# A change to a kernel

A Trainium2 kernel in raw Bass. Each change is traced through the code before it is run; then its result is given, and at the end why.

## The inputs

The reference program's inputs, by name, type and shape:

~~~text
x: float32 [1, 256, 512]
ctx_2048: float32 [1, 4096, 512]
L0_xattn_wq: float32 [512, 512]
L0_xattn_bq: float32 [512]
L0_xattn_wkv: float32 [1024, 512]
L0_xattn_bkv: float32 [1024]
L0_xattn_wp: float32 [512, 512]
L0_xattn_bp: float32 [512]
L0_attn_weight_qkv: float32 [3072, 512]
L0_attn_weight_proj: float32 [512, 2048]
L0_ffn_w_gate_up: float32 [4096, 512]
L0_ffn_w_down: float32 [512, 2048]
~~~

## The kernel

This version passes the check below. Parts that the changes do not touch are left out, as marked.

~~~python
from contextlib import ExitStack
import numpy as np
import concourse.bass as bass
from concourse import mybir
F32 = mybir.dt.float32
F32R = mybir.dt.float32r
BF16 = mybir.dt.bfloat16
ALU = mybir.AluOpType
ACT = mybir.ActivationFunctionType
AX = mybir.AxisListType
P = 128
N = 256
NT = N // P
D = 512
KT = D // P
M = 4096
H = 16
# ... lines 18 to 26 stand in the diff
CW = 4 * N
XSCALE = float(DH) ** -0.5
NKV = 4
QPG = 4
HD = 128
SSCALE = float(HD) ** -0.5
MASKED = -3.0e38
BLOCKS = NT * (NT + 1) // 2
MAGIC = 12582912.0
QMAX = 127.0
QMIN_SCALE = 1e-8
EPS = 1e-5
CTX0 = 2
NCTX = M // D
SK = CTX0 + NCTX
SV = SK + 1
SQ0 = SK + 2
FF0 = SQ0 + 2 * NKV
FF_UNITS = 4
NSTREAM = FF0 + 3 * FF_UNITS
class Order:
    def __init__(self, eng, sem):
        self.eng, self.sem, self.base, self.n, self.start = eng, sem, 0, 0, 0
# ... lines 50 to 58 left out
def positive(value):
    return not isinstance(value, int) or value > 0
def wait(eng, sem, value):
    if positive(value):
        eng.wait_ge(sem, value)
def perceiver(nc, x_in, stream, wq_in, wp_in, bias_cols, bias_rows, out):
    with ExitStack() as ctx:
        def sem(name):
            return ctx.enter_context(nc.semaphore(name))
        def sb(name, shape, dt, scope=None):
            return (scope or ctx).enter_context(nc.sbuf_tensor(name, shape, dt))
# ... lines 70 to 103 left out
        with ExitStack() as ab:
            v_all = sb("v_all", [P, H, MT, DH], F32, ab)
# ... lines 106 to 111 left out
                sx_row = sb("sx_row", [P, N], F32, prep)
                in_q = sb("in_q", [P, NT, D], BF16, prep)
                in_t = sb("in_t", [P, KT, N], BF16, prep)
                w_amax = sb("w_amax", [P, KT], F32, prep)
                w_inv = sb("w_inv", [P, KT], F32, prep)
                wq_s = sb("wq_s", [P, KT], F32, prep)
                wp_s = sb("wp_s", [P, KT], F32, prep)
            k_stack = [sb("k_stack0", [P, M], F32R, ab)]
            q_max = [sb("q_max0", [P, N], F32R, ab)]
            q_stack = [sb("q_stack0", [P, N], F32R, ab)]
            q_max.append(sb("q_max1", [P, N], F32R, ab))
            q_stack.append(sb("q_stack1", [P, N], F32R, ab))
            v_head = [sb("v_head0", [P, MT, DH], F32, ab)]
            with ExitStack() as a:
                wkv_h, wkv_l = [], []
                for i in range(2):
                    wkv_h.append(sb(f"wkv_h{i}", [P, KT, D], F32R, a))
                    wkv_l.append(sb(f"wkv_l{i}", [P, KT, D], F32R, a))
                kh_buf = sb("kh_buf", [P, KT, D], F32R, a)
                kl_buf = sb("kl_buf", [P, KT, D], F32R, a)
            with ExitStack() as b:
                k_stack.append(sb("k_stack1", [P, M], F32R, b))
# ... lines 134 to 139 stand in the diff
            h_ring.append(sb("h_ring2", [P, KT, D], F32R, cd))
            l_ring.append(sb("l_ring2", [P, KT, D], F32R, cd))
            xt_h = sb("xt_h", [P, KT, N], F32R, cd)
            xt_l = sb("xt_l", [P, KT, N], F32R, cd)
            out_q = sb("out_q", [P, NT, D], BF16, cd)
            out_t = sb("out_t", [P, KT, N], BF16, cd)
            with ExitStack() as c:
                mask = sb("mask", [P, P], F32, c)
                mask_r = sb("mask_r", [P, P], F32R, c)
                ident_r = sb("ident_r", [P, P], F32R, c)
                kt_h = sb("kt_h", [P, NKV, N], F32R, c)
                kt_l = sb("kt_l", [P, NKV, N], F32R, c)
                vs_h = sb("vs_h", [P, NT, NKV * HD], F32R, c)
                vs_l = sb("vs_l", [P, NT, NKV * HD], F32R, c)
                vg_h = sb("vg_h", [P, NT, HD], F32R, c)
                vg_l = sb("vg_l", [P, NT, HD], F32R, c)
                qt_h = sb("qt_h", [P, QPG, N], F32R, c)
                qt_l = sb("qt_l", [P, QPG, N], F32R, c)
                probs = sb("probs", [P, 2, BLOCKS * P], F32, c)
                pt_h = sb("pt_h", [P, 2, BLOCKS * P], F32R, c)
                pt_l = sb("pt_l", [P, 2, BLOCKS * P], F32R, c)
                ot_h = sb("ot_h", [P, QPG, N], F32R, c)
# ... lines 162 to 167 left out
        ps = ctx.enter_context(nc.psum_tensor("ps", [P, 8, 512], F32))
        def bank(i):
            return ps[:, i, :]
# ... lines 171 to 176 left out
        f_loaded = [sem(f"f_loaded{i}") for i in range(3)]
        h_ready, l_ready = sem("h_ready"), sem("l_ready")
        piece_loaded = [sem(f"piece_loaded{kt}") for kt in range(KT)]
        piece_h, piece_l, wv_loaded = sem("piece_h"), sem("piece_l"), sem("wv_loaded")
        x_loaded, rows_loaded, w_loaded = sem("x_loaded"), sem("rows_loaded"), [sem("w_loaded0"), sem("w_loaded1")]
        biases_loaded = sem("biases_loaded")
        w_used = sem("w_used")
        consts_ready = sem("consts_ready")
        pool_order, dve_order = sem("pool_order"), sem("dve_order")
        dve_order_b, dve_order_c = sem("dve_order_b"), sem("dve_order_c")
        var_ready, rstd_ready = sem("var_ready"), sem("rstd_ready")
        quant_ready, tr_done, tr_evac = sem("quant_ready"), sem("tr_done"), sem("tr_evac")
        diag_ready, row_done, row_evac = sem("diag_ready"), sem("row_done"), sem("row_evac")
        q_done, qh_ready, ql_ready = sem("q_done"), sem("qh_ready"), sem("ql_ready")
        q_stored = sem("q_stored")
        v_done, v_evac = sem("v_done"), sem("v_evac")
        k_done, kh_evac, kl_evac = sem("k_done"), sem("kh_evac"), sem("kl_evac")
        k_stored = [sem(f"k_stored{g}") for g in range(KT)]
        ks_loaded = [[sem(f"ks_loaded{i}_{half}") for half in range(2)] for i in range(2)]
        qm_loaded = [sem(f"qm_loaded{i}") for i in range(2)]
        qs_loaded = [sem(f"qs_loaded{i}") for i in range(2)]
        k0_loaded = sem("k0_loaded")
# ... lines 199 to 204 stand in the diff
        ot_evac, merge_done, o_done = sem("ot_evac"), sem("merge_done"), sem("o_done")
        proj_done = sem("proj_done")
        xhat_ready, xt_done, xth_ready, xtl_ready = sem("xhat_ready"), sem("xt_done"), sem("xth_ready"), sem("xtl_ready")
        mask_ready = sem("mask_ready")
        lin_done, linh_ready, linl_ready = sem("lin_done"), sem("linh_ready"), sem("linl_ready")
        sc_done, bias_ready, inv_ready = sem("sc_done"), sem("bias_ready"), sem("inv_ready")
        mask_rounded = sem("mask_rounded")
        pe_ready, pn_ready = sem("pe_ready"), sem("pn_ready")
        pt_done, pth_ready, ptl_ready = sem("pt_done"), sem("pth_ready"), sem("ptl_ready")
        vg_ready, av_done, oth_ready, otl_ready = sem("vg_ready"), sem("av_done"), sem("oth_ready"), sem("otl_ready")
        pp_done = sem("pp_done")
        gu_done, gate_ready, hid_ready = sem("gu_done"), sem("gate_ready"), sem("hid_ready")
        hth_ready, htl_ready = sem("hth_ready"), sem("htl_ready")
        down_done, down_added, out_stored = sem("down_done"), sem("down_added"), sem("out_stored")
        block = ctx.enter_context(nc.Block())
        def slot(s):
            return s % 2 if s < FF0 else (s - FF0 + 2) % 3
        def uses(s):
            return sum(slot(r) == slot(s) for r in range(CTX0 + 1, s + 1))
        def load(sp, s, which):
            sp.dma_start(f_ring[which][:], stream[s]).then_inc(f_loaded[which], 16)
        def high(act, s, which, loads):
# ... lines 227 to 234 left out
        def key_bank(c, g):
            return bank(g if isinstance(c, int) and c == 0 else g % 2)
        def value_bank(c, mt):
            return bank((4 if isinstance(c, int) and c == 0 else 2) + mt % 2)
# ... lines 239 to 259 left out
        def quantize(order, values, biggest, scale, inverse, tiles):
# ... lines 261 to 263 left out
            for t in range(tiles):
                order.step(nc.vector.tensor_scalar(values[:, t, :], values[:, t, :], inverse[:, t:t + 1],
                                                   MAGIC, ALU.mult, ALU.add))
            order.step(nc.vector.tensor_scalar(values, values, MAGIC, QMAX, ALU.subtract, ALU.min))
        def scales(order, biggest, scale, inverse):
            order.step(nc.vector.tensor_scalar(scale, biggest, 1.0 / QMAX, QMIN_SCALE, ALU.mult, ALU.max))
            order.step(nc.vector.reciprocal(inverse, scale))
        def quantize_tokens(order, values, tok_q, heads_maxima=None):
            order.step(nc.vector.tensor_reduce(amax[:], values[:] if heads_maxima is None else heads_maxima[:],
                                               axis=AX.X, op=ALU.max, apply_absolute_value=True))
            scales(order, amax[:], tok_s[:], tok_inv[:])
            for t in range(NT):
                order.step(nc.vector.tensor_scalar(values[:, t, :], values[:, t, :], tok_inv[:, t:t + 1],
                                                   MAGIC, ALU.mult, ALU.add))
                order.step(nc.vector.tensor_scalar(values[:, t, :], values[:, t, :], MAGIC, QMAX,
                                                   ALU.subtract, ALU.min))
                nc.vector.tensor_scalar_max(tok_q[:, t, :], values[:, t, :], -QMAX).then_inc(quant_ready, 1)
        def transpose_tokens(t, tok_q):
            to = bank(4 + t).bitcast(BF16).rearrange("p (k n) -> p k n", n=P)
            for kt in range(KT):
                last = nc.tensor.transpose(to[:, kt, :], tok_q[:, t, kt * P:(kt + 1) * P], ident_b[:])
            return last
# ... lines 286 to 294 stand in the diff
            return isinstance(u, int) and u == FF_UNITS - 1
        def needs_third(u):
            return not isinstance(u, int) or u + 2 < FF_UNITS
        @block.sync
        def _(sp):
            for kt in range(KT):
                sp.dma_start(wkv_raw[:, 0, kt, :], stream[0][:, kt, :]).then_inc(piece_loaded[kt], 16)
                sp.dma_start(f_ring[0][:, kt, :], stream[CTX0][:, kt, :]).then_inc(piece_loaded[kt], 16)
            sp.dma_start(wkv_raw[:, 1], stream[1]).then_inc(wv_loaded, 16)
            load(sp, CTX0 + 1, 1)
            sp.wait_ge(l_ready, CTX0)
            load(sp, CTX0 + 2, 0)
            def load_wp(half):
                sp.wait_ge(w_used, half + 1)
                sp.dma_start((o_all, w_raw)[half][:], wp_in.rearrange("(o p) i -> p o i", p=P)[
                    :, 2 * half:2 * half + 2, :]).then_inc(w_loaded[half], 16)
            def store_q():
                for g in range(KT):
                    sp.wait_ge(qh_ready, g + 1)
                    sp.dma_start(qh_dram[g * P:(g + 1) * P, :], qh_buf[:, g, :]).then_inc(q_stored, 16)
                    sp.wait_ge(ql_ready, g + 1)
                    sp.dma_start(ql_dram[g * P:(g + 1) * P, :], ql_buf[:, g, :]).then_inc(q_stored, 16)
# ... lines 317 to 329 left out
            def context_chunk(i, k):
                c = 2 * i + k
                last = isinstance(i, int) and c == NCTX - 1
                if k == 0 and not (isinstance(i, int) and i == 0):
                    load_k0(i - 1)
                for g in range(KT):
                    if k == 1 and g == 0 and not (isinstance(i, int) and i == 0):
# ... lines 337 to 343 left out
                    if isinstance(i, int) and c == 1 and g < 2:
# ... lines 345 to 372 left out
            def load_head_after(h, p):
                if not (isinstance(h, int) and h == 0):
# ... lines 375 to 383 left out
            with sp.Fori(0, H // 2 - 2) as i:
                load_head_after(2 * i + 1, 1)
                load_head_after(2 * i + 2, 0)
            load_head_after(H - 3, 1)
            sp.wait_ge(pv_done, 8 * (H - 2))
            load_v(1, H - 1)
# ... lines 390 to 395 left out
            sp.wait_ge(o_done, NT * H)
# ... lines 397 to 408 left out
        @block.gpsimd
        def _(pool):
            order = Order(pool, pool_order)
            def inverse_roots(nth):
                for t in range(NT):
                    pool.wait_ge(var_ready, NT * nth + t + 1)
                    nc.gpsimd.tensor_tensor(rstd[:, t:t + 1], var_eps[:, t:t + 1], minus_half[:, t:t + 1],
                                            ALU.pow).then_inc(rstd_ready, 1)
            order.step(nc.gpsimd.memset(minus_half[:], -0.5))
            for tile in (ident, ident_b):
                order.step(nc.gpsimd.memset(tile[:], 0.0))
            nc.gpsimd.memset(ones[:], 1.0).then_inc(consts_ready, 1)
            for tile in (ident, ident_b):
                nc.gpsimd.affine_select(out=tile[:], in_=tile[:], compare_op=ALU.not_equal, fill=1.0, base=0,
                                        pattern=[[-1, P]], channel_multiplier=1).then_inc(consts_ready, 1)
            nc.gpsimd.memset(ones_col[:], 1.0).then_inc(ones_set, 1)
            inverse_roots(0)
            pool.wait_ge(ql_ready, KT)
            pool.wait_ge(ones_set, 1)
            nc.gpsimd.memset(k_stack[0][SPLIT_ROWS:P, :].bitcast(F32), 1.0).then_inc(ones_set, 1)
            pool.wait_ge(k_done, KT * NCTX)
            pool.wait_ge(ones_set, 2)
# ... lines 431 to 443 stand in the diff
                sum_chunks(h, h)
            with pool.Fori(1, H // 2 - 1) as i:
                sum_chunks(2 * i, 0)
                sum_chunks(2 * i + 1, 1)
            sum_chunks(H - 2, 0)
            pool.wait_ge(o_done, NT * H)
            order.step(nc.gpsimd.memset(mask[:], 0.0))
            nc.gpsimd.affine_select(out=mask[:], in_=mask[:], compare_op=ALU.is_ge, fill=MASKED, base=0,
                                    pattern=[[-1, P]], channel_multiplier=1).then_inc(mask_ready, 1)
            inverse_roots(1)
            pool.wait_ge(linl_ready, 4)
            def copy_group(g):
                wait(pool, av_done, 4 * g)
                nc.gpsimd.tensor_copy(vg_h[:], vs_h[:, :, bass.ts(g, HD)].bitcast(F32)).then_inc(vg_ready, 1)
                nc.gpsimd.tensor_copy(vg_l[:], vs_l[:, :, bass.ts(g, HD)].bitcast(F32)).then_inc(vg_ready, 1)
            def low_part(s, w):
                pool.wait_ge(h_ready, s + 1)
                nc.gpsimd.tensor_tensor(l_ring[w][:], f_ring[w][:], h_ring[w][:].bitcast(F32),
                                        ALU.subtract).then_inc(l_ready, 1)
            copy_group(0)
            with pool.Fori(0, NKV - 1) as g:
                low_part(2 * g + SQ0 + 2, 0)
# ... lines 466 to 470 left out
        def _(act):
# ... lines 472 to 495 left out
            def context_chunk(i, k):
                c = 2 * i + k
                first, second = (isinstance(i, int) and c == n for n in range(2))
# ... lines 499 to 504 left out
                for g in range(KT):
                    act.wait_ge(k_done, 4 * c + g + 1)
                    wait(act, k_stored[g], 32 * c)
# ... lines 508 to 512 left out
                    evacuate_tokens(0, in_t)
                    evacuate_transposed(3, (5, 6), wq_t)
                for mt in range(4):
                    if second and mt == 3:
                        evacuate_transposed(4, (7, 4), wp_t)
                    act.wait_ge(v_done, 4 * c + mt + 1)
                    nc.scalar.copy(v_all[:, :, 4 * c + mt, :],
                                   value_bank(c, mt).rearrange("p (h d) -> p h d", d=DH)).then_inc(v_evac, 1)
                if second:
                    act.wait_ge(row_done, 1)
                    nc.scalar.copy(swp_row[:], bank(5)).then_inc(row_evac, 1)
                    act.wait_ge(row_done, 2)
                    nc.scalar.copy(sx_row[:], bank(6)[:, 0:N]).then_inc(row_evac, 1)
            context_chunk(0, 0)
            context_chunk(0, 1)
            with act.Fori(1, NCTX // 2) as i:
                context_chunk(i, 0)
                context_chunk(i, 1)
            def evacuate_output(h):
                act.wait_ge(sums_used, h + 1)
                nc.scalar.copy(o_t[:], bank(7)).then_inc(ot_evac, 1)
            def maximum_row(h, p):
                act.wait_ge(mrow_done, h + 1)
# ... lines 536 to 548 stand in the diff
            exponentials(0, first=True)
            maximum_row(1, 1)
            with act.Fori(0, H // 2 - 1) as i:
                exponentials(2 * i + 1)
                maximum_row(2 * i + 2, 0)
                exponentials(2 * i + 2)
                maximum_row(2 * i + 3, 1)
            exponentials(H - 1)
            evacuate_output(H - 1)
            evacuate_tokens(4, out_t)
            high(act, SV, 1, uses(SV))
            def normalized_high(nth):
                for u in range(2):
                    act.wait_ge(xt_done, 2 * nth + u + 1)
                    nc.scalar.copy(xt_h[:, 2 * u:2 * u + 2, :].rearrange("p k n -> p (k n)"),
                                   bank(6 + u)).then_inc(xth_ready, 1)
            def flat(ap):
                return ap.rearrange("p a n -> p (a n)")
            normalized_high(0)
            for u in range(2):
                act.wait_ge(lin_done, 1 + u)
                nc.scalar.copy(flat(kt_h[:, 2 * u:2 * u + 2, :]), bank(4 + u)).then_inc(linh_ready, 1)
            high(act, SQ0, 0, uses(SQ0))
# ... lines 572 to 581 left out
            def exponential(j, g):
                wait(act, pt_done, 4 * g + j - 1)
# ... lines 584 to 593 left out
            def group(g):
                first, more = isinstance(g, int) and g == 0, not is_last(g)
                def transposed_high(j):
                    act.wait_ge(pt_done, 4 * g + j + 1)
                    wait(act, av_done, 4 * g + j - 1)
# ... lines 599 to 617 left out
                wait(act, pp_done, NT * g)
# ... lines 619 to 662 left out
            def silu(u, v):
                act.wait_ge(gu_done, 4 * u + 2 * v + 1)
                wait(act, hid_ready, 2 * u + v - 1)
                nc.scalar.activation(gate[:, v, :], bank(v), ACT.Silu).then_inc(gate_ready, 1)
            def hidden_high(u, v):
                act.wait_ge(hid_ready, 2 * u + v + 1)
                if v == 0:
                    wait(act, down_done, NT * u)
# ... lines 671 to 693 left out
        def _(dve):
# ... lines 695 to 717 left out
            def split_queries():
                dve.wait_ge(row_evac, 2)
                for g in range(KT):
# ... lines 721 to 725 left out
                    nc.vector.tensor_scalar(qh_buf[:, g, :].bitcast(F32R), q_f, biases[:, g:g + 1], None,
                                            ALU.add).then_inc(qh_ready, 1)
                    dve.wait_ge(qh_ready, g + 1)
                    nc.vector.scalar_tensor_tensor(out=ql_buf[:, g, :].bitcast(F32R), in0=q_f, scalar=biases[:, g:g + 1],
                                                   in1=qh_buf[:, g, :], op0=ALU.add,
                                                   op1=ALU.subtract).then_inc(ql_ready, 1)
                    dve.wait_ge(ql_ready, g + 1)
            def k_low(c, g):
                dve.wait_ge(kh_evac, 4 * c + g + 1)
                nc.vector.scalar_tensor_tensor(out=kl_buf[:, g, :], in0=key_bank(c, g),
                                               scalar=biases[:, KT + g:KT + g + 1],
                                               in1=kh_buf[:, g, :].bitcast(F32), op0=ALU.add,
# ... lines 738 to 760 left out
            for t in range(NT):
                order.step(nc.vector.tensor_tensor(x_cur[:, t, :], x_cur[:, t, :], bp_row[:], ALU.add))
            weight_and_token_rows()
            split_queries()
            def first_maxima(first, last, mc0=0):
                for j in range(first, last):
                    dve.wait_ge(max_done, 2 * mc0 + j + 1)
                    nc.vector.reduce_max(m_part[:, mc0 + j // NT, j % NT:j % NT + 1], bank(4 + j % 2),
                                         AX.X).then_inc(max_read, 1)
            def chunk_maxima(h, first, last):
                for j in range(first, last):
                    dve.wait_ge(max_done, 16 * h + j + 1)
                    nc.vector.reduce_max(m_part[:, j // NT, j % NT:j % NT + 1], maximum_bank(j),
                                         AX.X).then_inc(max_read, 1)
# ... lines 775 to 787 left out
            def negate_maximum(h):
                dve.wait_ge(max_read, 16 * h + 16)
                order.step(nc.vector.tensor_reduce(neg_m[:], m_part[:].rearrange("p c t -> p t c"), axis=AX.X,
                                                   op=ALU.max, negate=True))
                order.step(nc.vector.tensor_reduce(neg_hl[:, :, 0].bitcast(F32R),
                                                   m_part[:].rearrange("p c t -> p t c"), axis=AX.X, op=ALU.max,
                                                   negate=True))
                for t in range(NT):
                    nc.vector.tensor_scalar(neg_hl[:, t, 1:2], neg_m[:, t:t + 1], neg_hl[:, t, 0:1], None,
                                            ALU.subtract).then_inc(negm_ready, 1)
            def normalize_output(h):
                dve.wait_ge(merge_done, h + 1)
                groups = merge_bank().rearrange("p (u g d) -> p u d g", u=2 * NT, d=DH)
                added = merge_bank()[:, N:N + NT * DH].rearrange("p (t d) -> p t d", t=NT)
                order.step(nc.vector.tensor_reduce(den[:], groups[:, NT:2 * NT, 0, :], axis=AX.X, op=ALU.add))
                order.step(nc.vector.tensor_reduce(added, groups[:, 0:NT, :, :], axis=AX.X, op=ALU.add))
                order.step(nc.vector.reciprocal(r_den[:], den[:]))
                for t in range(NT):
                    nc.vector.scalar_tensor_tensor(out=o_all[:, t, bass.ts(h, DH)], in0=added[:, t, :],
                                                   scalar=r_den[:, t:t + 1], in1=bv_row[:, bass.ts(h, DH)],
                                                   op0=ALU.mult, op1=ALU.add).then_inc(o_done, 1)
            def output_maximum(part, first, last):
                dve.wait_ge(o_done, NT * last)
                order.step(nc.vector.tensor_reduce(a_part[:, :, part], o_all[:, :, first * DH:last * DH], axis=AX.X,
# ... lines 812 to 825 stand in the diff
                head(2 * i + 1)
                head(2 * i + 2)
                order.leave(4, H // 2 - 2)
            head(H - 3)
            head(H - 2, after=False)
# ... lines 831 to 842 stand in the diff
            output_maximum(1, H - 2, H - 1)
            for n in range(2, NSUMS):
                add_last(n)
            normalize_output(H - 1)
            output_maximum(2, H - 1, H)
            quantize_tokens(order, o_all, out_q, a_part)
            for t in range(NT):
                dve.wait_ge(proj_done, t + 1)
                order.step(nc.vector.scalar_tensor_tensor(out=x_hat[:, t, :], in0=bank(t), scalar=tok_s[:, t:t + 1],
                                                          in1=swp_row[:], op0=ALU.mult, op1=ALU.mult))
                order.step(nc.vector.tensor_tensor(x_cur[:, t, :], x_cur[:, t, :], x_hat[:, t, :], ALU.add))
                row_statistics(order, t)
            normalize_rows(dve, 1)
            def flat(ap):
                return ap.rearrange("p a n -> p (a n)")
            def low_of(to, whole, high_part, done):
                nc.vector.tensor_tensor(to, whole, high_part.bitcast(F32), ALU.subtract).then_inc(done, 1)
            def normalized_low(nth):
                for u in range(2):
                    dve.wait_ge(xth_ready, 2 * nth + u + 1)
                    low_of(flat(xt_l[:, 2 * u:2 * u + 2, :]), bank(6 + u), flat(xt_h[:, 2 * u:2 * u + 2, :]),
                           xtl_ready)
# ... lines 865 to 889 left out
            def invert(j, g):
                dve.wait_ge(pe_ready, 8 * g + 2 * j + 2)
                wait(dve, pn_ready, 8 * g + 2 * j - 2)
                nc.vector.reciprocal(s_inv[:, j % 2, :], s_sum[:, j % 2, :]).then_inc(inv_ready, 1)
            def group(g):
                first, more = isinstance(g, int) and g == 0, not is_last(g)
# ... lines 896 to 937 left out
            for t in range(NT):
                dve.wait_ge(pp_done, NT * (NKV - 1) + t + 1)
                order.step(nc.vector.tensor_tensor(x_cur[:, t, :], x_cur[:, t, :], bank(6 + t), ALU.add))
# ... lines 941 to 972 left out
            for t in range(NT):
                dve.wait_ge(down_done, NT * (FF_UNITS - 1) + t + 1)
                nc.vector.tensor_tensor(x_cur[:, t, :], x_cur[:, t, :], bank(4 + t), ALU.add).then_inc(down_added, 1)
        @block.tensor
        def _(pe):
# ... lines 978 to 1004 left out
            def project_queries():
                pe.wait_ge(diag_ready, KT)
                nc.tensor.matmul(bank(5), ones[:], diag[:].rearrange("p a n -> p (a n)"), start=True,
                                 stop=True).then_inc(row_done, 1)
                pe.wait_ge(diag_ready, KT + NT)
                nc.tensor.matmul(bank(6)[:, 0:N], ones[:], diag[:, 0:NT, :].rearrange("p a n -> p (a n)"),
                                 start=True, stop=True).then_inc(row_done, 1)
                pe.wait_ge(tr_evac, 6)
                for g in range(KT):
                    to = bank(7 if g < 2 else 4)[:, (g % 2) * N:(g % 2 + 1) * N]
                    for kt in range(KT):
                        last = nc.tensor.matmul(to, wq_t[:, kt, at128(g)], in_t[:, kt, :], start=kt == 0,
                                                stop=kt == KT - 1)
                    if g % 2 == 1:
                        last.then_inc(q_done, 1)
            def first_maximum_tile(j, k_at, read):
                wait(pe, max_read, read)
                nc.tensor.matmul(bank(4 + j % 2), q_max[0][0:SPLIT_ROWS, at128(j % NT)],
                                 k_stack[0][0:SPLIT_ROWS, k_at], start=True, stop=True).then_inc(max_done, 1)
            def maxima(h, p, loads, first, last):
                for j in range(first, last):
                    if j == 0:
                        pe.wait_ge(qm_loaded[p], 48 * loads)
# ... lines 1028 to 1040 stand in the diff
            def context_chunk(i, k):
                c = 2 * i + k
                first, second, last_one = (isinstance(i, int) and c == n for n in (0, 1, NCTX - 1))
                if not first:
                    split_chunk(c + CTX0)
                def key_block(g, kt):
                    return three_pass(key_bank(c, g), wkv_h[0][:, kt, at128(g)], wkv_l[0][:, kt, at128(g)],
                                      h_ring[k][:, kt, :], l_ring[k][:, kt, :], kt == 0, kt == KT - 1)
                if first:
                    for kt in range(KT):
                        wait_piece(pe, kt, piece_h, h_ready, 2)
                        wait_piece(pe, kt, piece_l, l_ready, 2)
                        for g in range(KT):
                            last = key_block(g, kt)
                            if kt == KT - 1:
                                last.then_inc(k_done, 1)
                else:
                    for g in range(KT):
                        wait(pe, kl_evac, 4 * c + g - 1)
                        for kt in range(KT):
                            last = key_block(g, kt)
                        last.then_inc(k_done, 1)
                if first:
# ... lines 1064 to 1067 left out
                for mt in range(4):
                    if second and mt == 3:
                        transpose_wp()
                    wait(pe, v_evac, 4 * c + mt - 1)
# ... lines 1072 to 1077 left out
                            pe.wait_ge(qm_loaded[0], 48)
                            pe.wait_ge(k0_loaded, 48 * i)
                            pe.wait_ge(ql_ready, KT)
                        first_maximum_tile(mt, bass.ts(2 * i - 2 + mt // NT, D), 0 if mt < 2 else 4 * i - 5 + mt)
                    if last_one and mt in (1, 2):
                        pe.wait_ge(k0_loaded, 48 * 4)
                        for j in (10 + 2 * mt, 11 + 2 * mt):
                            first_maximum_tile(j, slice(j // NT * D, (j // NT + 1) * D), j - 1)
                    if last_one and mt == 3:
                        maxima(1, 1, 1, 0, 2)
                if k == 1 and not second:
                    pe.wait_ge(max_read, 4 * i)
                if second:
                    project_queries()
            pe.wait_ge(consts_ready, 3)
            keep_busy(10, 7)
            context_chunk(0, 0)
            context_chunk(0, 1)
            with nc.tensor.Fori(1, NCTX // 2 - 1) as i:
                context_chunk(i, 0)
                context_chunk(i, 1)
            context_chunk(NCTX // 2 - 1, 0)
# ... lines 1100 to 1106 stand in the diff
                last.then_inc(mrow_done, 1)
# ... lines 1108 to 1114 stand in the diff
            def scores(h, p, loads, c):
                if c == 0:
                    pe.wait_ge(mrow_ready, h + 1)
                    pe.wait_ge(qs_loaded[p], 48 * loads)
                if isinstance(h, int) and 8 * h + c == 1:
                    pe.wait_ge(v_evac, MT)
                wait(pe, exp_done, 8 * h + c - 1)
                for k in range(4):
                    last = nc.tensor.matmul(ps[:, 2 * (c % 2) + k // 2, (k % 2) * N:(k % 2 + 1) * N],
                                            k_stack[p][0:SPLIT_ROWS + MAX_ROWS, at128(4 * c + k)],
                                            q_stack[p][0:SPLIT_ROWS + MAX_ROWS, :], start=True, stop=True)
                last.then_inc(s_done, 1)
            def values(h, p, loads, c):
                pe.wait_ge(exp_done, 8 * h + c + 1)
                if c == 0:
                    pe.wait_ge(vh_loaded[p], 16 * loads)
                    wait(pe, ot_evac, h)
# ... lines 1132 to 1138 stand in the diff
                pe.wait_ge(sums_done, NSUMS * h + NSUMS)
                denominators(p_sum[:, p, :]).then_inc(sums_used, 1)
            def denominators(probabilities):
                for k in range(4):
                    last = nc.tensor.matmul(bank(7)[k * DH:(k + 1) * DH, N:2 * N], ones_col[:],
                                            probabilities[:, k * N:(k + 1) * N], start=False, stop=False,
                                            skip_group_check=True)
                return last
            def head(h, p, loads, next_loads, after_loads, first=False):
                def next_maxima(start, end):
                    maxima(h + 1, 1 - p, next_loads, start, end)
                def score(c):
# ... lines 1151 to 1181 stand in the diff
                if after_loads is not None:
                    maxima(h + 2, p, after_loads, 2, 3)
            def last_head(h, p, loads):
                for i in range(4):
                    scores(h, p, loads, 2 * i)
                    scores(h, p, loads, 2 * i + 1)
                    if i == 0:
                        summed_denominators(h - 1, 1 - p)
                    if i == 2:
                        merge(h - 1, last_two=True)
                    if i > 0:
                        values(h, p, loads, 2 * i - 2)
                        values(h, p, loads, 2 * i - 1)
                for c in (CHUNKS - 2, CHUNKS - 1):
                    values(h, p, loads, c)
                summed_denominators(h, p)
            maximum_rows(0)
            pe.wait_ge(ones_set, 3)
            maxima(1, 1, 1, 2, 3)
            head(0, 0, 1, 1, 2, first=True)
            with nc.tensor.Fori(0, H // 2 - 2) as i:
                head(2 * i + 1, 1, i + 1, i + 2, i + 2)
                head(2 * i + 2, 0, i + 2, i + 2, i + 3)
# ... lines 1205 to 1211 stand in the diff
                keep_busy(2 if t else 10, 3)
                pe.wait_ge(quant_ready, NT + t + 1)
                transpose_tokens(t, out_q).then_inc(tr_done, 1)
            keep_busy(2, 3)
            for t in range(NT):
                pe.wait_ge(tr_evac, 7 + t)
                for kt in range(KT):
                    last = nc.tensor.matmul(bank(t), out_t[:, kt, at128(t)], wp_t[:, kt, :], start=kt == 0,
                                            stop=kt == KT - 1)
                last.then_inc(proj_done, 1)
            def transpose_normalized(nth):
                keep_busy(16 if nth == 1 else 10, 3)
                for t in range(NT):
                    pe.wait_ge(xhat_ready, NT * nth + t + 1)
                    for kt in range(KT):
                        last = nc.tensor.transpose(
                            bank(6 + kt // 2)[:, (kt % 2) * N + t * P:(kt % 2) * N + (t + 1) * P],
                            x_hat[:, t, at128(kt)], ident[:])
                        if t == NT - 1 and kt % 2 == 1:
                            last.then_inc(xt_done, 1)
                keep_busy(3, 3)
            def project_to_columns(w, u, to, after_norm=None):
                for v in range(2):
                    whole = to[:, v * N:(v + 1) * N]
                    if after_norm is not None and v == 0:
                        for kt in range(KT):
                            if kt % 2 == 0:
                                pe.wait_ge(xth_ready, 2 * after_norm + kt // 2 + 1)
                            for part in (h_ring, l_ring):
                                nc.tensor.matmul(whole, part[w][:, kt, at128(2 * u)], xt_h[:, kt, :],
                                                 start=kt == 0 and part is h_ring, stop=False)
# ... lines 1243 to 1268 left out
            def scores(j, g):
                pe.wait_ge(linl_ready, 2 * g + 5 + j // 2)
                wait(pe, pe_ready, 8 * g + 2 * j - 2)
                if isinstance(g, int) and g == 0 and j == 0:
# ... lines 1273 to 1280 left out
            def group(g):
                first, more = isinstance(g, int) and g == 0, not is_last(g)
# ... lines 1283 to 1287 left out
                def transpose_probs(j):
                    pe.wait_ge(pn_ready, 8 * g + 2 * j + 2)
                    wait(pe, ptl_ready, 4 * g + j)
# ... lines 1291 to 1294 left out
                def values(j):
                    pe.wait_ge(ptl_ready, 4 * g + j + 1)
                    wait(pe, otl_ready, 4 * g + j)
# ... lines 1298 to 1363 left out
            def gate_and_up(u, v, s, w, after_norm=None):
                split_chunk(s)
                wait(pe, hid_ready, 2 * u + v - 1)
                for q in range(2):
                    project_to_columns(w, q, bank(2 * q + v), after_norm if q == 0 else None).then_inc(gu_done, 1)
            def unit(u):
# ... lines 1370 to 1374 left out
                for half in range(2):
                    pe.wait_ge(htl_ready, 2 * u + half + 1)
                    for t in range(NT):
                        for kt in (2 * half, 2 * half + 1):
                            last = three_pass(bank(4 + t), ht_h[:, kt, at128(t)], ht_l[:, kt, at128(t)],
                                              h_ring[w][:, kt, :], l_ring[w][:, kt, :],
                                              isinstance(u, int) and u == 0 and kt == 0,
# ... lines 1382 to 1437 left out
~~~

## The check

Each version is built for the chip and then run in the instruction-level simulator with its race detector on. The run must end, and the outputs must be finite and agree with the reference within bounds. A version can fail by a data race, a semaphore race, a deadlock, NaN or inf, wrong values, a read of memory that it has not written, or a refusal by the build. The simulator fills memory that was never written with NaN and refuses most reads of bytes that still belong to an earlier tile.

## Change 1, to the kernel above

~~~diff
--- before.py
+++ after.py
@@ -18,9 +18,10 @@
 DH = D // H
 HPG = P // DH
 SPLIT_ROWS = 3 * DH
-SUM_CHUNKS = (0, 1, 2, 4, 5, 6)
+SUM_CHUNKS = (0, 1, 3, 4, 5, 6)
+IN_SUM = SUM_CHUNKS + (2,)
 NSUMS = len(SUM_CHUNKS) - 1
-SUMS_BEFORE = (-2, -1, 0, None, 1, 1, 2, None)
+SUMS_BEFORE = (-2, -1, 0, None, 1, 1, None, None)
 MAX_ROWS = 2
 MT = M // P
 CHUNKS = MT // 4
@@ -134,6 +135,7 @@
                 p_ring = sb("p_ring", [P, 4, CW], F32, b)
                 v_head.append(sb("v_head1", [P, MT, DH], F32, b))
                 p_sum = sb("p_sum", [P, 2, CW], F32, b)
+                p_pair = sb("p_pair", [P, CW], F32, b)
                 o_t = sb("o_t", [P, 2 * N], F32, b)
         with ExitStack() as cd:
             f_ring.append(sb("f_ring2", [P, KT, D], F32, cd))
@@ -199,6 +201,7 @@
         ones_set = sem("ones_set")
         vh_loaded = [sem(f"vh_loaded{i}") for i in range(2)]
         sums_done, sums_used = sem("sums_done"), sem("sums_used")
+        pair_done = sem("pair_done")
         max_done, max_read = sem("max_done"), sem("max_read")
         negm_ready, mrow_done, mrow_ready = sem("negm_ready"), sem("mrow_done"), sem("mrow_ready")
         s_done, exp_done, pv_done = sem("s_done"), sem("exp_done"), sem("pv_done")
@@ -286,9 +289,9 @@
         def maximum_row_bank():
             return bank(5)[SPLIT_ROWS:SPLIT_ROWS + MAX_ROWS, 0:N]
         def merge_bank():
-            return bank(5)
+            return bank(6)
         def maximum_bank(j):
-            return bank((6, 4, 6)[j] if j < 3 else 4 + j % 3)
+            return bank((5, 4, 6)[j] if j < 3 else 4 + j % 3)
         def is_last(g):
             return isinstance(g, int) and g == NKV - 1
         def is_last_unit(u):
@@ -431,13 +434,17 @@
             nc.gpsimd.memset(k_stack[1][SPLIT_ROWS:P, :].bitcast(F32), 1.0).then_inc(ones_set, 1)
             def sum_chunks(h, p):
                 for n, c in enumerate(SUM_CHUNKS[1:]):
-                    pool.wait_ge(exp_done, 8 * h + c + 1)
+                    if c == 3:
+                        pool.wait_ge(pair_done, h + 1)
+                    else:
+                        pool.wait_ge(exp_done, 8 * h + c + 1)
                     if n == 0:
                         wait(pool, sums_used, h - 1)
                     else:
                         pool.wait_ge(sums_done, NSUMS * h + n)
                     nc.gpsimd.tensor_tensor(p_sum[:, p, :], p_ring[:, 0, :] if n == 0 else p_sum[:, p, :],
-                                            p_ring[:, c % 4, :], ALU.add).then_inc(sums_done, 1)
+                                            p_pair[:] if c == 3 else p_ring[:, c % 4, :],
+                                            ALU.add).then_inc(sums_done, 1)
             for g in range(KT):
                 pool.wait_ge(k_stored[g], 32 * NCTX)
             for h in range(2):
@@ -536,13 +543,15 @@
                 nc.scalar.copy(q_stack[p][SPLIT_ROWS:SPLIT_ROWS + MAX_ROWS, :], maximum_row_bank()).then_inc(mrow_ready, 1)
             def exponentials(h, first=False):
                 for c in range(CHUNKS):
-                    if c == 2 and not first:
+                    if c == 3 and not first:
                         evacuate_output(h - 1)
                     act.wait_ge(s_done, 8 * h + c + 1)
                     wait(act, pv_done, 8 * h + c - 3)
                     summed = SUMS_BEFORE[c]
                     if summed is not None:
                         wait(act, sums_done, NSUMS * h + summed)
+                    elif c >= 6:
+                        act.wait_ge(pair_done, h + 1)
                     nc.scalar.activation(p_ring[:, c % 4, :], ps[:, 2 * (c % 2):2 * (c % 2) + 2, :].rearrange(
                         "p b n -> p (b n)"), ACT.Exp, scale=XSCALE).then_inc(exp_done, 1)
             maximum_row(0, 0)
@@ -812,14 +821,22 @@
                                                    op=ALU.max, apply_absolute_value=True))
             negate_maximum(0)
             chunk_maxima(1, 0, 3)
+            def add_pair(h):
+                dve.wait_ge(exp_done, 8 * h + 4)
+                wait(dve, sums_done, NSUMS * (h - 1) + 2)
+                nc.vector.tensor_tensor(p_pair[:], p_ring[:, 2, :], p_ring[:, 3, :], ALU.add).then_inc(pair_done, 1)
             def head(h, after=True):
                 first = isinstance(h, int) and h == 0
-                chunk_maxima(h + 1, 3, 16)
+                chunk_maxima(h + 1, 3, 11)
+                add_pair(h)
+                chunk_maxima(h + 1, 11, 16)
                 negate_maximum(h + 1)
+                if after:
+                    chunk_maxima(h + 2, 0, 1)
                 if not first:
                     normalize_output(h - 1)
                 if after:
-                    chunk_maxima(h + 2, 0, 3)
+                    chunk_maxima(h + 2, 1, 3)
             head(0)
             with dve.Fori(0, H // 2 - 2) as i:
                 order.enter(4, i, 10)
@@ -831,12 +848,17 @@
             output_maximum(0, 0, H - 2)
             def add_last(n):
                 h, c = H - 1, SUM_CHUNKS[n + 1]
-                dve.wait_ge(exp_done, 8 * h + c + 1)
+                if c == 3:
+                    add_pair(h)
+                    dve.wait_ge(pair_done, h + 1)
+                else:
+                    dve.wait_ge(exp_done, 8 * h + c + 1)
                 if n == 0:
                     dve.wait_ge(sums_used, h - 1)
                 dve.wait_ge(sums_done, NSUMS * h + n)
                 nc.vector.tensor_tensor(p_sum[:, 1, :], p_ring[:, 0, :] if n == 0 else p_sum[:, 1, :],
-                                        p_ring[:, c % 4, :], ALU.add).then_inc(sums_done, 1)
+                                        p_pair[:] if c == 3 else p_ring[:, c % 4, :],
+                                        ALU.add).then_inc(sums_done, 1)
             add_last(0)
             add_last(1)
             normalize_output(H - 2)
@@ -1028,13 +1050,15 @@
                     if j % 8 == 0:
                         pe.wait_ge(ks_loaded[p][j // 8], 48 * (loads - 1 + p))
                     if j == 0:
-                        pe.wait_ge(max_read, 16 * h - 1)
+                        pe.wait_ge(max_read, 16 * h if isinstance(h, int) and h == 1 else 16 * h - 2)
                     elif j == 1:
                         pe.wait_ge(max_read, 16 * h)
+                    elif j == 2:
+                        wait(pe, o_done, NT * (h - 2))
                     elif j == 4:
                         pe.wait_ge(mrow_ready, h)
                     else:
-                        pe.wait_ge(max_read, 16 * h + (j - 1 if j in (2, 3) else j - 2))
+                        pe.wait_ge(max_read, 16 * h + (j - 1 if j == 3 else j - 2))
                     nc.tensor.matmul(maximum_bank(j), q_max[p][0:SPLIT_ROWS, at128(j % NT)],
                                      k_stack[p][0:SPLIT_ROWS, j // NT * D:(j // NT + 1) * D],
                                      start=True, stop=True).then_inc(max_done, 1)
@@ -1100,7 +1124,8 @@
             context_chunk(NCTX // 2 - 1, 1)
             def maximum_rows(h):
                 pe.wait_ge(negm_ready, NT * h + NT)
-                wait(pe, o_done, NT * (h - 1))
+                if not (isinstance(h, int) and h == H - 1):
+                    pe.wait_ge(max_read, 16 * h + 17)
                 for t in range(NT):
                     last = nc.tensor.matmul(maximum_row_bank()[:, at128(t)], neg_hl[:, t, :], ident[:],
                                             start=True, stop=True)
@@ -1108,7 +1133,9 @@
             def merge(h, last_two=False):
                 pe.wait_ge(ot_evac, h + 1)
                 if not last_two:
-                    pe.wait_ge(max_read, 16 * (h + 2) + 14)
+                    pe.wait_ge(max_read, 16 * (h + 2) + 15)
+                else:
+                    pe.wait_ge(o_done, NT * h)
                 for t in range(2 * NT):
                     last = nc.tensor.transpose(merge_bank()[:, at128(t)], o_t[:, at128(t)], ident[:])
                 last.then_inc(merge_done, 1)
@@ -1132,7 +1159,7 @@
                 for k in range(4):
                     last = nc.tensor.matmul(bank(7)[k * DH:(k + 1) * DH, 0:N], v_head[p][:, 4 * c + k, :],
                                             p_ring[:, c % 4, k * N:(k + 1) * N], start=c == 0, stop=c == CHUNKS - 1)
-                if c not in SUM_CHUNKS:
+                if c not in IN_SUM:
                     last = denominators(p_ring[:, c % 4, :])
                 last.then_inc(pv_done, 1)
             def summed_denominators(h, p):
@@ -1151,31 +1178,34 @@
                     scores(h, p, loads, c)
                 def value(c):
                     values(h, p, loads, c)
-                next_maxima(3, 4)
                 score(0)
-                next_maxima(4, 5)
+                next_maxima(3, 5)
                 score(1)
                 next_maxima(5, 7)
+                score(2)
+                next_maxima(7, 8)
+                score(3)
+                next_maxima(8, 10)
                 if not first:
                     summed_denominators(h - 1, 1 - p)
-                next_maxima(7, 8)
-                score(2)
-                score(3)
-                next_maxima(8, 11)
-                for c in range(3):
+                next_maxima(10, 11)
+                score(4)
+                next_maxima(11, 12)
+                score(5)
+                next_maxima(12, 14)
+                for c in range(4):
                     value(c)
-                next_maxima(11, 12)
-                score(4)
-                next_maxima(12, 14)
-                score(5)
-                next_maxima(14, 16)
+                next_maxima(14, 15)
                 score(6)
+                next_maxima(15, 16)
+                if after_loads is not None:
+                    maxima(h + 2, p, after_loads, 0, 1)
+                score(7)
                 if not first:
                     merge(h - 1)
-                score(7)
                 if after_loads is not None:
-                    maxima(h + 2, p, after_loads, 0, 2)
-                for c in range(3, 7):
+                    maxima(h + 2, p, after_loads, 1, 2)
+                for c in range(4, 7):
                     value(c)
                 maximum_rows(h + 1)
                 value(7)
@@ -1205,7 +1235,6 @@
             head(H - 3, 1, H // 2 - 1, H // 2, H // 2)
             head(H - 2, 0, H // 2, H // 2, None)
             last_head(H - 1, 1, H // 2)
-            pe.wait_ge(o_done, NT * (H - 1))
             keep_busy(2, 3)
             merge(H - 1, last_two=True)
             for t in range(NT):
~~~

### Trace

1. Hunks in order.
 - Constants: the sum takes chunks 0,1,3,4,5,6; `IN_SUM` adds 2; `NSUMS` stays 5; `SUMS_BEFORE[6]` becomes None.
 - SBUF `p_pair` [128,1024] F32, 4096 B per partition, scope b. Semaphore `pair_done`.
 - Banks: merge moves 5 to 6; maxima tile j=0 moves 6 to 5.
 - Pool: for c=3 it waits `pair_done` and adds `p_pair`.
 - ScalarE: `evacuate_output` moves to c=3; chunks 6 and 7 wait `pair_done`.
 - VectorE: new `add_pair`, and the maxima reads are split around it and around normalization.
 - `add_last`: pair form for c=3.
 - TensorE: new waits in maxima, `maximum_rows` and `merge`; fewer denominators; a new head order; one `o_done` wait removed before the tail.

2. Is each chunk summed once? Pool n=0 takes 0+1, n=1 the pair 2+3, then 4, 5, 6. Chunk 7 is the only c outside `IN_SUM`, so TensorE adds it directly. All eight are counted once, and NSUMS = 6-1 = 5 agrees.

3. Ring reuse, slot c%4. For head h:
 - c=0 overwrites old chunk 4, whose sum is n=2 of h-1: 5(h-1)+3 = 5h-2, matching -2.
 - c=1: old chunk 5, 5h-1. c=2: old chunk 6, 5h.
 - c=3: old chunk 7, covered by `pv_done` 8h.
 - c=4 and c=5 overwrite 0 and 1, wait 5h+1.
 - c=6 and c=7 overwrite 2 and 3: `act.wait_ge(pair_done, h + 1)`, with `pv_done` 8h+3 and 8h+4.
 All readers are covered.

4. `p_pair`: VectorE writes after `exp_done` 8h+4, so chunks 2 and 3 are written. Could it overwrite a pair Pool still reads? `wait(dve, sums_done, NSUMS * (h - 1) + 2)` is Pool's n=1 of the previous head. At h=0 the value is -3 and the helper skips it; at h=1 it is 2. The first read follows `pair_done` 1. Both engines may access SBUF, and the shapes are [128,1024] throughout. `order.enter(4, i, 10)`: two negate steps and three normalize steps per head, two heads, still 10, because `add_pair` uses its own semaphore.

5. Space: scope b becomes 16384+16384+4096+8192+4096+2048 = 51200 B. Scope a holds six 8192 B buffers, 49152 B, and was above the old b at 47104 B. Comparing those scopes, the higher one rises by 2048 B. The outer declarations are left out, so no total can be formed.

6. Bank 5. On the start path, first-maxima tile 15 uses bank 5, and maxima(1, j=0) waits `max_read` 16, so tile 15 was read. `maximum_rows(0)` waits 17, which is the read of that j=0; VectorE does it in `chunk_maxima(1, 0, 3)` after `negate_maximum(0)`. In general j=0 of H' waits 16H'-2, i.e. 14 reads of H'-1, and the last bank-5 tile there is j=13. The row for h then waits 16h+17, the read of j=0 of h+1. Tile j=4 waits `mrow_ready` h, so ScalarE has copied the row. For row 15 the extra wait is absent, but `negm_ready` 32 follows all reads of head 15, and no maxima(16) exists.

7. Banks 4 and 6. j=1 (bank 4) waits 16H', covering old j=15. j=3 waits 2 reads, covering j=1. j=5 (bank 6) waits 3, covering j=2; later tiles wait j-2, covering j-3. Merge in head h waits 16(h+1)+15, so j=14, the last bank-6 tile of h+1, was read. Does j=2 of h+2 hit the merge bank while VectorE uses it? It waits `o_done` NT*h, so head h-1 is normalized, and the last normalize op follows the write of `added`. For maxima(2, j=2) the value is 0 and skipped; j=1 before it waited 32. For maxima(1, j=2) `maximum_rows(0)` came first, and the old bank-6 row was evacuated before `split_queries` by `row_evac` 2, which precedes `ql_ready`. No bank race is found.

8. Head order, tested for a cycle at h=1. Scores 0 to 3 interleave with tiles 3 to 9 of head 2; tile 9 needs 7 reads. Then `summed_denominators(0)` waits `sums_done` 5. ScalarE's chunk 3 evacuates head 0 after `sums_used` 1, available there. Score 4 needs exp chunk 2, and score 5 needs chunk 3. VectorE stops at `add_pair` after reading tile 10, at 11 reads. Tile 13 needs exactly 11, so TensorE reaches values 0..3; these need exps 0..3 only. Tile 14 needs 12 reads, after `add_pair`, which needs exp chunk 3. Exp 4 needs value 0 and sum 1. No cycle.

9. Second half at h=1. Score 6 needs exp 4; tile 15 needs 13 reads; maxima(3, j=0) needs 14 reads of head 2; score 7 needs exp 5. VectorE reads tiles up to 15, negates, reads j=0 of head 3, then waits `merge_done`. Merge(0) needs `ot_evac` 1 and 47 reads, both reachable without normalization. Row 2 needs j=0 of head 3, read before normalization. j=2 at the end waits `o_done` 2, after `normalize_output(0)`. At head 13, row 14 waits 241, and maxima(15, j=0) supplies it. Head 14's merge(13) waits 255, reached. Head 0 has no merge or normalization.

10. Moved load demand: maxima(h+2, p, j=0) now precedes score 7 of h, and it waits `qm_loaded[p]` and `ks_loaded[p][0]`. Must the sync queue see `s_done` 8h+8 first? That would hang. The body of `load_head_after` is left out. The load is in two halves with a semaphore each; j<8 reads columns 0 to 2047, which scores 0 to 3 finish with. The printed lines neither confirm nor refute an early load of half 0.

11. `m_part`, `neg_hl`, `o_t`. The read of j=0 of h+2 writes `m_part` after `negate_maximum(h + 1)`, whose readers are `order.step` operations, the same sequence as `chunk_maxima(1, 0, 3)` after negate 0; the class body is partly left out. `neg_hl` is rewritten only after `max_done` of tile 15, issued after the previous row matmuls; the Trainium skill's tensor-engine page says matmuls start and complete in program order. The same order protects `o_t`: chunk 2's `s_done` 8h+3 lies after merge(h-2).

12. Bank 7. Value 0 of head h waits `ot_evac` h. Its `start` matmuls clear the bits of all four quadrants. Chunk 7's denominators then overwrite columns N..2N where no chunk wrote before, and `summed_denominators` adds. The PSUM page of the Trainium skill gives overwrite on a clear bit, so dropping chunk 3's direct denominators leaves no stale data.

13. Last head, 15. `add_last(0)` waits `exp_done` 122, `sums_used` 14 and `sums_done` 75; the last means Pool has finished head 14, so the two incrementing engines are ordered. `add_last(1)` runs `add_pair(15)` with `exp_done` 124, then `pair_done` 16 and `sums_done` 76. Exp 3 needs `sums_used` 15, issued at i=0. Value 0, at i=1, follows scores 2 and 3 and waits `ot_evac` 15. Merge(14) at i=2 waits `o_done` 28, reached by head 14's normalization of 13. Exp 6 and 7 need `pair_done` 16, given before VectorE waits for merge 15.

14. Removed wait: `o_done` 30 before the tail is now inside `merge(H - 1, last_two=True)`. `keep_busy(2, 3)` may run earlier, in bank 3 if its second argument is the bank. Exp chunk 7 reads bank 3, and value 7 waits `exp_done` 128 first. Closed.

15. Weighing. The riskiest new bank access is maxima j=2 over the merged output, closed by `wait(pe, o_done, NT * (h - 2))`; the riskiest buffer access is closed by the `pair_done` wait for chunks 6 and 7. What remains open is the unseen load order in step 10 and the small growth in step 5. No printed line shows a fault, so a pass is forecast, with a hang from step 10 the main alternative.

Verdict before the run: it passes the check (chance of passing: 79 in 100).

### Result

The version passed the check. It also gave the right result on a Trainium2 chip.

## Why change 1 passed

A near version failed with a data race:

~~~text
PsumBankConflict: PSUM bank conflict (core 0): PE WRITE(ps) and the earlier DVE READ(ps) both use PSUM bank 5, partitions 0-31, and nothing orders them: the earlier instruction is DVE instruction #130 and engine PE is only synchronized with DVE instructions through #128.
Prior Instruction I-1801 : DVE TensorReduce wait:S[max_done]>=16 out=[dt.float32@m_part_set+15:[[16, 128], [1, 1]]] in=[dt.float32@ps_set+2560:[[4096, 128], [1, 512]]] op=AluOpType.max axis=AxisListType.X  update:S[max_read]++1
[cut]
~~~

From that version to this one:

~~~diff
--- before.py
+++ after.py
@@ -1051,5 +1051,5 @@
                         pe.wait_ge(ks_loaded[p][j // 8], 48 * (loads - 1 + p))
                     if j == 0:
-                        pe.wait_ge(max_read, 16 * h - 2)
+                        pe.wait_ge(max_read, 16 * h if isinstance(h, int) and h == 1 else 16 * h - 2)
                     elif j == 1:
                         pe.wait_ge(max_read, 16 * h)
@@ -1135,4 +1135,6 @@
                 if not last_two:
                     pe.wait_ge(max_read, 16 * (h + 2) + 15)
+                else:
+                    pe.wait_ge(o_done, NT * h)
                 for t in range(2 * NT):
                     last = nc.tensor.transpose(merge_bank()[:, at128(t)], o_t[:, at128(t)], ident[:])
@@ -1234,5 +1236,4 @@
             head(H - 2, 0, H // 2, H // 2, None)
             last_head(H - 1, 1, H // 2)
-            pe.wait_ge(o_done, NT * (H - 1))
             keep_busy(2, 3)
             merge(H - 1, last_two=True)
~~~

The easiest break is the first use of bank 5 for tile 0. The startup tiles write `bank(4 + j % 2)`, so startup tile 15 lies in bank 5, while `maximum_bank(0)` now also gives bank 5 (it was 6). The regular wait, `16 * h - 2`, covers 14 reads. That suffices for later heads, whose last bank-5 tile is 13 (`4 + j % 3`), but at h=1 it leaves tile 15 unread. The passing line waits `16 * h if isinstance(h, int) and h == 1`, so 16 reads.

The near version waited for 14. Its message shows this: DVE instruction #130 waits `max_done` >= 16, writes `m_part_set+15` and reads `ps_set+2560`, which is 5*512, bank 5. PE is synchronized only through #128, the read of tile 13. The message does not print the PE instruction; it is likely the matmul of `maxima(1, 1, 1, 0, 2)` at j=0.

The deciding rule, that a TensorE write and a VectorE read of one bank and quadrant must be ordered, comes from the message and from the PSUM page of the Trainium skill. That page also says the chip reports the collision as an error; no chip run of the near version is shown.

The trace in hindsight. The forecast was right. Step 6 decided it: "maxima(1, j=0) waits `max_read` 16, so tile 15 was read" is the wait whose absence the message reports; step 15 ranks another access as riskiest. The near version also lacked the `o_done` 28 wait of merge(14), which step 13 reads; the message does not report that one. Step 8 says values 0..3 "need exps 0..3 only"; `values` at c=0 also waits `vh_loaded[p]` and `ot_evac` h, and ScalarE makes that evacuation before exp 3, so no cycle follows. The other numbers recount. Step 10 rested on the left-out load body; the pass settles that no hang arises there, and also that the memory of step 5 fits. Step 11 leaned on a partly left-out class, and step 14 on reading the second argument of `keep_busy` as a bank.

To carry over. When a PSUM tile of a rotating maximum moves to another bank, recount its wait separately for the first trip if a startup path uses a different bank rotation: the count that covers the steady rotation may leave the startup's last tile unread.
